# A change to a kernel

A Trainium2 kernel in raw Bass. Each change is traced through the code before it is run; then its result is given, and at the end why.

## The inputs

From the reference program:

~~~python
kernel_name = 'mk_perceiver_d2_seqx_r2_989c77'
~~~

The reference program's inputs, by name, type and shape:

~~~text
x: float32 [1, 512, 512]
ctx_1024: float32 [1, 8192, 512]
L0_xattn_W_Q: float32 [512, 512]
L0_xattn_b_Q: float32 [512]
L0_xattn_W_K: float32 [512, 512]
L0_xattn_b_K: float32 [512]
L0_xattn_W_V: float32 [512, 512]
L0_xattn_b_V: float32 [512]
L0_xattn_W_O: float32 [512, 512]
L0_xattn_b_O: float32 [512]
L0_attn_W_in: float32 [512, 512]
L0_attn_Kx: float32 [256, 1, 3]
L0_attn_Kz: float32 [256, 1, 3]
L0_attn_W_xproj: float32 [48, 256]
L0_attn_W_dt: float32 [256, 32]
L0_attn_b_dt: float32 [256]
L0_attn_A_log: float32 [256, 8]
L0_attn_D: float32 [256]
L0_attn_W_out: float32 [512, 512]
L0_ffn_wg: float32 [512, 8]
L0_ffn_W1: float32 [8, 512, 2048]
L0_ffn_b1: float32 [8, 2048]
L0_ffn_W2: float32 [8, 2048, 512]
L0_ffn_b2: float32 [8, 512]
L1_xattn_in_proj_weight: float32 [1536, 512]
L1_xattn_in_proj_bias: float32 [1536]
L1_xattn_out_w: float32 [512, 512]
L1_xattn_out_b: float32 [512]
L1_attn_Wq: float32 [512, 512]
L1_attn_Wk: float32 [512, 512]
L1_attn_Wv: float32 [512, 512]
L1_attn_Wb: float32 [512, 4]
L1_attn_conv_q: float32 [4, 512]
L1_attn_conv_k: float32 [4, 512]
L1_attn_conv_v: float32 [4, 512]
L1_attn_g_rms: float32 [128]
L1_attn_Wo: float32 [512, 512]
L1_attn_ln_g: float32 [512]
L1_attn_ln_b: float32 [512]
L1_ffn_router_w: float32 [8, 512]
L1_ffn_router_b: float32 [8]
L1_ffn_gate_w: float32 [8, 2048, 512]
L1_ffn_up_w: float32 [8, 2048, 512]
L1_ffn_down_w: float32 [8, 512, 2048]
~~~

## The kernel

This version passes the check below. Parts that the changes do not touch are left out, as marked.

~~~python
from contextlib import ExitStack
import concourse.bass as bass
from concourse import mybir
F32 = mybir.dt.float32
F32R = mybir.dt.float32r
I32 = mybir.dt.int32
U32 = mybir.dt.uint32
ALU = mybir.AluOpType
ACT = mybir.ActivationFunctionType
X = mybir.AxisListType.X
P = 128
TOK, D = 512, 512
TT, KD = TOK // P, D // P
# ... lines 14 to 17 left out
HEADS, DH = 16, 32
EPS = 1e-5
INNER, DSTATE, DTRANK = 256, 8, 32
DHEADS = 4
# ... lines 22 to 32 left out
    def up(self):
        self.total += self.unit
        return self.sem, self.unit
    def at(self, n):
        assert n > 0
        return self.sem, self.base + n * self.unit
# ... lines 39 to 41 left out
class Core:
# ... lines 43 to 46 left out
        self.psum = ctx.enter_context(nc.psum_tensor("psum", [P, 8, 512], F32))
        self.bank = [self.psum[:, b, :] for b in range(8)]
# ... lines 49 to 56 left out
    def signals(self, stage, names):
        return [self.semaphore(stage, n) for n in names.split()]
# ... lines 59 to 63 left out
        for engine in (self.pe, self.act, self.dve, self.pool, self.sp):
# ... lines 65 to 72 left out
class ProjectContext:
# ... lines 74 to 79 left out
    BESIDE = {"statistics": 9, "root": 10, "rows": 12, "turn": 16, "columns": 17, "query": (24, 28, 32, 36),
# ... lines 81 to 84 left out
        self.c, self.A, self.S, self.x, self.const, self.attention = c, A, S, x, const, attention
    def run(self):
        c, a = self.c, self.attention
        with ExitStack() as st:
# ... lines 89 to 94 left out
            self.nothing = c.sb(st, "nothing", [P, D], side="right")
            self.vrow = c.sb(st, "vrow", [P, HEADS, CHUNK // P, DH], side="right")
            self.w_high, self.w_low, self.ctx_high, self.ctx_low = c.signals(st, "w_high w_low ctx_high ctx_low")
            self.k_made, self.v_made, self.k_high, self.k_low, self.v_copied = c.signals(st, "k_made v_made k_high k_low v_copied")
            self.w_in = c.landings(st, "w_in_0 w_in_1 w_in_2 w_in_3")
            self.ctx_in, self.bias_in, self.x_in = c.landings(st, "ctx_in bias_in x_in")
            self.zeroed, = c.signals(st, "zeroed")
# ... lines 102 to 122 left out
        A, S, a = self.A, self.S, self.attention
# ... lines 124 to 182 left out
        w, cparts, bank, a = self.w, self.cparts, self.c.bank, self.attention
# ... lines 184 to 216 left out
    def on_act(self, act):
# ... lines 218 to 233 left out
        def beside(i):
            if i == self.BESIDE["root"]:
                a.norm.root_on_act(act)
            if i == self.BESIDE["columns"]:
# ... lines 238 to 246 left out
        for m in range(self.CHUNKS):
# ... lines 248 to 250 left out
            for b in range(KD):
# ... lines 252 to 255 left out
                act.activation(self.kparts[:, b, 0, :], self.c.bank[self.K_BANK + b % 2], ACT.Identity, bias=self.bk[:, l, b:b + 1]).then_inc(*self.k_high.up())
# ... lines 257 to 269 left out
    def on_dve(self, dve):
# ... lines 271 to 275 left out
        def beside(i):
# ... lines 277 to 279 left out
            if i == self.BESIDE["rows"]:
# ... lines 281 to 313 left out
class LateValues:
    ROOM, TILES, PRODUCTS = 4, CHUNK // P, 3 * KD
    def __init__(self, c, S, st, late, banks):
        self.c, self.S, self.late, self.banks = c, S, late, [c.bank[b] for b in banks]
# ... lines 318 to 321 left out
        self.made, self.copied = c.signals(st, "late_made late_copied")
    def hold_weights(self, st, side="left"):
        self.rows = self.c.sb(st, f"late_rows{self.late[0]}", [P, 2, HEADS, self.TILES, DH], side=side)
        self.w = self.c.sb(st, f"late_w{self.late[0]}", [P, 2, KD, D], F32R, side=side)
    def hold_context(self, st, side="left"):
# ... lines 327 to 334 left out
    def store(self, sp, i):
        sp.wait_ge(*self.copied.at((i + 1) * self.TILES))
        sp.dma_start(values_of_chunk(self.S, 1, ProjectContext.LATE[self.late[0] + i]), self.rows[:, i % 2].rearrange("p h t d -> p h (t d)")).then_inc(*self.out[i % 2].up())
# ... lines 338 to 351 left out
    def on_act(self, act, u):
# ... lines 353 to 356 left out
        act.copy(self.rows[:, i % 2, :, t, :], self.banks[u % 2].rearrange("p (h d) -> p h d", h=HEADS)).then_inc(*self.copied.up())
class Normalize:
    def __init__(self, c, st, x, name, banks=range(KD), left=True):
        self.c, self.x, self.left = c, x, left
        self.taken = 0 if left else TT
        self.rows = c.sb(st, name + "_rows", [P, TT, D])
        self.cols = c.sb(st, name + "_cols", [P, KD, TOK])
# ... lines 364 to 367 left out
        self.stat, self.root, self.row, self.turned, self.col = c.signals(st, f"{name}_stat {name}_root {name}_row {name}_turned {name}_col")
# ... lines 369 to 371 left out
    def statistics_on_dve(self, dve):
# ... lines 373 to 380 left out
        dve.tensor_scalar(self.std[:, :, 0], self.mv[:, :, 1], EPS, None, ALU.add).then_inc(*self.stat.up())
    def rows_on_dve(self, dve):
        dve.wait_ge(*self.root.at(1))
        dve.reciprocal(self.std[:, :, 0], self.std[:, :, 1]).then_inc(*self.stat.up())
        dve.wait_ge(*self.stat.at(self.taken + TT + 2))
        for t in range(TT):
            dve.tensor_scalar(self.rows[:, t, :], self.x[:, t, :], self.mv[:, t, 0:1], self.std[:, t, 0:1], ALU.subtract, ALU.mult).then_inc(*self.row.up())
# ... lines 388 to 390 left out
    def root_on_act(self, act):
        act.wait_ge(*self.stat.at(self.taken + TT + 1))
        act.activation(self.std[:, :, 1], self.std[:, :, 0], ACT.Sqrt).then_inc(*self.root.up())
    def columns_on_act(self, act):
        for t in range(TT):
            act.wait_ge(*self.turned.at(t + 1))
            act.copy(self.cols[:, :, t * P:(t + 1) * P], self.banks[t].rearrange("p (k n) -> p k n", k=KD)).then_inc(*self.col.up())
    def on_pe(self, pe):
        for t in range(TT):
            pe.wait_ge(*self.row.at(t + 1))
            for k in range(KD):
                last = pe.transpose(self.banks[t][:, k * P:(k + 1) * P], self.rows[:, t, k * P:(k + 1) * P], self.c.ident[:])
# ... lines 403 to 409 left out
class CrossAttention:
# ... lines 411 to 426 left out
    def __init__(self, c, A, S, x, l, late=None):
        self.c, self.A, self.S, self.x, self.l, self.late = c, A, S, x, l, late
# ... lines 429 to 445 left out
    def hold(self, st):
# ... lines 447 to 463 left out
        self.q_made, self.q_f, self.q_high, self.q_low = c.signals(st, "q_made q_f q_high q_low")
        self.first, self.first_read, self.columns, self.negated, self.ones_row = c.signals(st, "first_scores first_read maxima_columns maxima_negated ones_row")
# ... lines 466 to 469 left out
        self.norm = Normalize(c, st, self.x, f"ln_a{l}", banks, left=l == 1)
# ... lines 471 to 497 left out
    def run(self):
        c, l = self.c, self.l
        with ExitStack() as st:
# ... lines 501 to 510 left out
            self.rows = c.sb(st, f"head_rows{l}", [P, TT, D])
            self.at = c.sb(st, f"heads{l}", [P, KD, TOK])
            self.wo_in, = c.landings(st, "wo_in")
            self.second, self.second_half, self.exp, self.half = c.signals(st, "second_scores second_half exp_done exp_half")
            self.sum_pool, self.sum_dve, self.weighed, self.taken = c.signals(st, "sum_by_pool sum_by_dve block_weighed partial_taken")
            self.folded, self.inverse, self.finished, self.biased = c.signals(st, "head_folded total_inverse head_finished head_biased")
            self.at_turned, self.at_copied, self.out_made, self.out_added = c.signals(st, "at_turned at_copied out_made out_added")
# ... lines 518 to 525 left out
        for at, which in ((0, 0), (1, 1), (2, 0)):
# ... lines 527 to 531 left out
        for at, which in ((0, 0), (1, 0), (2, 1)):
# ... lines 533 to 565 left out
    def query_on_pe(self, pe, b):
# ... lines 567 to 569 left out
        linear_t(pe, self.q_banks[b], self.wq, self.norm.cols, b).then_inc(*self.q_made.up())
# ... lines 571 to 587 left out
    def ones_on_act(self, act, s, part):
        act.copy(self.ks[s][part][3 * DH:self.KROWS, :], self.c.ones[3 * DH:self.KROWS, 0:1].to_broadcast([1, self.PART])).then_inc(*self.ones_row.up())
# ... lines 590 to 624 left out
        part, at = divmod(keys, self.PART)
# ... lines 626 to 632 left out
    def first_on_dve(self, dve, k):
# ... lines 634 to 636 left out
        if i == self.UNITS - 1:
            dve.wait_ge(*self.first_read.at(k + 1))
            dve.tensor_reduce(self.col_max[:], self.maxima[:, h % 2], X, ALU.max).then_inc(*self.columns.up())
            if h > 1:
                dve.wait_ge(*self.row_in[h % 2].at(TT * (h // 2)))
            dve.wait_ge(*self.columns.at(h + 1))
            dve.tensor_scalar(self.neg_max[:, h % 2, :], self.col_max[:], -1.0, None, ALU.mult).then_inc(*self.negated.up())
    def on_pe(self, pe):
        c, ks, qs, vs, pt, bank = self.c, self.ks, self.qs, self.vs, self.pt, self.c.bank
# ... lines 646 to 709 left out
        def turn_heads(k):
            pe.wait_ge(*self.biased.at((k + 1) * HEADS // KD))
            b = k if k < self.EARLY_OUT else self.SECOND_BANK + 1
            for t in range(TT):
                last = pe.transpose(bank[b][:, t * P:(t + 1) * P], self.rows[:, t, k * P:(k + 1) * P], c.ident[:])
# ... lines 715 to 789 left out
    def on_dve(self, dve):
        bank = self.c.bank
        def finish_head(h):
            folded = bank[self.OUT_BANK][:, 0:TT * (DH + 1)].rearrange("p (t d) -> p t d", t=TT)
            dve.wait_ge(*self.folded.at(h + 1))
            dve.reciprocal(self.total[:, :, None], folded[:, :, DH:DH + 1]).then_inc(*self.inverse.up())
            dve.wait_ge(*self.inverse.at(h + 1))
            rows = self.rows[:, :, h * DH:(h + 1) * DH]
            dve.tensor_tensor(rows, folded[:, :, 0:DH], self.total[:, :, None].to_broadcast([P, TT, DH]), ALU.mult).then_inc(*self.finished.up())
# ... lines 799 to 801 left out
            dve.tensor_tensor(rows, rows, self.bv[:, None, h * DH:(h + 1) * DH].to_broadcast([P, TT, DH]), ALU.add).then_inc(*self.biased.up())
# ... lines 803 to 833 left out
class SelectiveScan:
# ... lines 835 to 838 left out
        self.c, self.A, self.S, self.x = c, A, S, x
    def run(self):
        c, CB = self.c, self.CB
        with ExitStack() as st:
# ... lines 843 to 848 left out
            self.summed = c.sb(st, "conv_sum", [P, KD, TOK])
# ... lines 850 to 865 left out
            self.edge, self.h_made, self.h_copied, self.tap, self.silued = c.signals(st, "edge h_made h_copied conv_tap silued")
            self.proj_made, self.dt_copied, self.bc_done, self.dt_made = c.signals(st, "proj_made dt_copied bc_done dt_made")
            self.soft_in, self.soft_abs, self.soft_act, self.soft_out, self.clipped = c.signals(st, "soft_in soft_abs soft_act soft_out clipped")
            self.decayed, = c.signals(st, "decayed")
            self.bc_out, self.term_in = c.landings(st, "bc_out_0 bc_out_1"), c.landings(st, "term_in_0 term_in_1")
            self.step, self.scanned, self.weighed, self.added = c.signals(st, "scan_step scanned state_weighed state_added")
            self.y_made, self.out_made, self.x_added = c.signals(st, "y_made scan_out_made scan_x_added")
# ... lines 873 to 903 left out
    def on_pe(self, pe):
        c, CB, bank = self.c, self.CB, self.c.bank
# ... lines 906 to 908 left out
        for b in range(KD):
            linear_t(pe, bank[b], self.w_in, self.norm.cols, b).then_inc(*self.h_made.up())
        pe.wait_ge(*self.chan_in.at(2))
        pe.wait_ge(*self.silued.at(CB))
# ... lines 913 to 929 left out
        pe.wait_ge(*self.silued.at(KD))
# ... lines 931 to 942 left out
    def on_act(self, act):
        c, CB, bank = self.c, self.CB, self.c.bank
        self.norm.on_act(act)
        def silu(b):
            act.wait_ge(*self.tap.at((b + 1) * self.TAPS))
            act.activation(self.conv[:, b, :], self.summed[:, b, :], ACT.Silu).then_inc(*self.silued.up())
# ... lines 949 to 957 left out
        for which in range(2):
            act.activation(self.bc[:, which, :], bank[5 + which][0:DSTATE, :], ACT.Tanh, scale=(-1.0, 1.0)[which]).then_inc(*self.bc_done.up())
        act.wait_ge(*self.soft_abs.at(1))
        act.activation(self.soft_tmp[:], self.soft_tmp[:], ACT.Exp, scale=-1.0).then_inc(*self.soft_act.up())
        act.wait_ge(*self.soft_act.at(1))
        act.activation(self.soft_tmp[:], self.soft_tmp[:], ACT.Ln, bias=1.0).then_inc(*self.soft_act.up())
        def decays(i):
            if i >= self.RING:
                act.wait_ge(*self.scanned.at(i - self.RING + 1))
            act.activation(self.decay[:, i % self.RING, :], self.delta[i % CB], ACT.Exp, scale=self.rate[:, i % CB, i // CB:i // CB + 1]).then_inc(*self.decayed.up())
# ... lines 968 to 972 left out
    def on_dve(self, dve):
        c, CB, bank, chan = self.c, self.CB, self.c.bank, self.chan
# ... lines 975 to 980 left out
        for b in range(KD):
            dve.wait_ge(*self.h_copied.at(b + 1))
            dve.tensor_scalar(self.summed[:, b, :], self.padded[:, b, 0:TOK], chan[:, b, 0:1], None, ALU.mult).then_inc(*self.tap.up())
            for j in range(1, self.TAPS):
                dve.wait_ge(*self.tap.at(self.TAPS * b + j))
                dve.scalar_tensor_tensor(self.summed[:, b, :], self.padded[:, b, j:j + TOK], chan[:, b, j:j + 1], self.summed[:, b, :], ALU.mult, ALU.add).then_inc(*self.tap.up())
# ... lines 987 to 1005 left out
        dve.wait_ge(*self.silued.at(KD))
# ... lines 1007 to 1029 left out
class Router:
    def __init__(self, c, st, l, norm, wr, br):
        n = f"route{l}_"
        self.c, self.norm, self.wr, self.br = c, norm, wr, br
# ... lines 1034 to 1040 left out
        self.scored, self.logit, self.top, self.indexed, self.hot_made = c.signals(st, f"{n}scored {n}logit {n}top {n}indexed {n}hot")
        self.chosen_made, self.counted, self.rank_made = c.signals(st, f"{n}chosen {n}counted {n}rank")
    def scores_on_pe(self, pe):
        pe.wait_ge(*self.norm.col.at(KD))
        for t in range(TT):
            for k in range(KD):
                last = pe.matmul(self.c.bank[4][:, t * EXPERTS:(t + 1) * EXPERTS], self.norm.cols[:, k, t * P:(t + 1) * P], self.wr[:, k, :], start=k == 0, stop=k == KD - 1)
# ... lines 1048 to 1057 left out
    def best_on_dve(self, dve):
# ... lines 1059 to 1069 left out
        dve.tensor_tensor(self.hot[:], self.c.iota[:, None, None, 0:EXPERTS].to_broadcast([P, TT, 2, EXPERTS]),
                          self.indexf[:, :, 0:2, None].to_broadcast([P, TT, 2, EXPERTS]), ALU.is_equal).then_inc(*self.hot_made.up())
# ... lines 1072 to 1077 left out
class Experts:
# ... lines 1079 to 1081 left out
    def __init__(self, c, A, S, x, l, out=None):
        self.c, self.A, self.S, self.x, self.l, self.out = c, A, S, x, l, out
# ... lines 1084 to 1087 left out
    def run(self):
        c, l = self.c, self.l
        with ExitStack() as st:
# ... lines 1091 to 1127 left out
            self.zeroed, self.plan, self.exped, self.slot_made, self.rows_known = c.signals(st, "zeroed plan exped slot_made rows_known")
            self.high, self.low = c.signals(st, "piece_high piece_low")
            self.x_turned, self.xg_high, self.xg_low = c.signals(st, "x_turned xg_high xg_low")
            self.used, self.silu, self.h_done, self.h_turned, self.gelu, self.ht_high, self.ht_low = c.signals(st, "piece_used silu_done h_done h_turned gelu_done ht_high ht_low")
            self.y_done, self.x_added = c.signals(st, "y_done x_added")
            self.first_ranked, self.selected = c.signals(st, "first_ranked selected")
            self.placed, self.spread_made, self.spread_turned, self.spread_copied, self.last_made = c.signals(st, "placed spread_made spread_turned spread_copied last_made")
# ... lines 1135 to 1189 left out
    def plan_top1_on_dve(self, dve):
# ... lines 1191 to 1205 left out
        dve.reciprocal(weight, total).then_inc(*plan.up())
# ... lines 1207 to 1210 left out
        dve.tensor_tensor(prod[:], hot, self.c.iota[:, None, 0:EXPERTS].to_broadcast([P, TT, EXPERTS]), ALU.mult).then_inc(*plan.up())
# ... lines 1212 to 1225 left out
    def plan_top2_on_dve(self, dve):
# ... lines 1227 to 1240 left out
        dve.reciprocal(w1, w2).then_inc(*plan.up())
# ... lines 1242 to 1259 left out
        dve.tensor_tensor(prod[:], prod[:], more[:, None, :].to_broadcast([P, TT, EXPERTS]), ALU.mult).then_inc(*plan.up())
        dve.tensor_tensor(self.chosen[:], router.rank[:], own[:, None, :].to_broadcast([P, TT, EXPERTS]), ALU.add).then_inc(*plan.up())
# ... lines 1262 to 1274 left out
        dve.tensor_tensor(self.owner[:], end[0:1, None, :].to_broadcast([1, MORE1, EXPERTS]),
                          c.iota[0:1, 0:MORE1, None].to_broadcast([1, MORE1, EXPERTS]), ALU.is_le).then_inc(*plan.up())
# ... lines 1277 to 1317 left out
    def on_pool(self, pool):
        pool.wait_ge(*self.norm.row.at(TT))
        for n in range(self.choices):
            pool.wait_ge(*self.rows_known.at(n + 1))
            for t in range(TT):
                pool.indirect_dma_start(self.S["x_slots"], bass.IndirectOffsetOnAxis(ap=self.row_of[:, n, t:t + 1], axis=0), self.norm.rows[:, t, :], None).then_inc(*self.x_sent.up())
# ... lines 1324 to 1329 left out
    def back(self, t, n):
        return (self.norm.rows[:, t, :], self.norm.cols[:, t, :])[n]
    def on_pe(self, pe):
        c, bank, ht, cut, JB = self.c, self.c.bank, self.ht, self.cut, self.JB
        def select_x():
            pe.wait_ge(*self.selected.at(TT))
            for k in range(KD):
                for t in range(TT):
                    last = pe.matmul(bank[self.X_BANK][:, k * P:(k + 1) * P], self.norm.rows[:, t, k * P:(k + 1) * P], self.select[:, t, :], start=t == 0, stop=t == TT - 1)
# ... lines 1339 to 1410 left out
        bank, JB, last_piece = self.c.bank, self.JB, self.tiles * self.pieces
# ... lines 1412 to 1461 left out
        bank, JB, last_piece = self.c.bank, self.JB, self.tiles * self.pieces
# ... lines 1463 to 1483 left out
            dve.tensor_tensor(to, source, high.bitcast(F32), ALU.subtract).then_inc(*self.ht_low.up())
        def add_back():
            for t in range(TT):
                dve.wait_ge(*self.y_back[t].at(self.choices))
                for n in range(self.choices):
                    if n:
                        dve.wait_ge(*self.x_added.at(t * self.choices + n))
                    dve.scalar_tensor_tensor(self.x[:, t, :], self.back(t, n), self.gate[n][:, t:t + 1], self.x[:, t, :], ALU.mult, ALU.add).then_inc(*self.x_added.up())
        for g in range(self.EARLY_LOWS, self.AHEAD):
            low(g)
        x_low(0)
        for j in range(self.tiles):
            g, per = j * self.pieces + self.AHEAD, self.pieces // FB - 1
            if j + 1 == self.SPREAD_TILE:
                self.spread_last_on_dve(dve)
            for fb in range(FB):
                for i in range(per):
                    low(g + per * fb + i)
                leave_hidden(j, fb)
                if fb:
                    leave_turned(j, fb - 1)
            for db in range(FB):
                low(g + self.pieces - FB + db)
                if db == 0:
                    leave_turned(j, FB - 1)
                if db == 1 and j + 1 < self.tiles:
                    x_low(j + 1)
            if not self.two:
                if j > 1:
                    dve.wait_ge(*self.y_out[j % 2].at(j // 2))
                if j + 1 == self.tiles:
                    add_back()
                dve.wait_ge(*self.used.at((j + 1) * self.pieces))
                dve.wait_ge(*self.bias2_in[j % 2].at(j // 2 + 1))
                dve.tensor_tensor(self.yrow[:, j % 2, :], bank[self.OUT_BANK], self.bias2[:, j % 2, :], ALU.add).then_inc(*self.y_done.up())
        if self.two:
            add_back()
        for t in range(TT):
            dve.wait_ge(*self.last_made.at(t + 1))
            dve.wait_ge(*self.x_added.at((t + 1) * self.choices))
            dve.tensor_tensor(self.x[:, t, :], self.x[:, t, :], bank[t], ALU.add).then_inc(*self.x_added.up())
            if not self.two:
                dve.wait_ge(*self.x_added.at(TT * self.choices + t + 1))
                leave_statistics(self.c, dve, self.x, t)
def over_heads(mask):
    return mask[:, None, :].to_broadcast([P, DHEADS, P])
def heads_of(bank):
    return bank.rearrange("p (h n) -> p h n", h=DHEADS)
def flat(a):
    return a.rearrange("p h n -> p (h n)")
class DeltaRule:
    STEPS = (LEVELS - 1) * TT
    def __init__(self, c, A, x):
        self.c, self.A, self.x = c, A, x
    def run(self):
        c = self.c
        with ExitStack() as st:
            self.w = [c.sb(st, "dw_" + n, [P, KD, D]) for n in "qkvo"]
            self.wb = c.sb(st, "dw_b", [P, KD, DHEADS])
            self.taps = c.sb(st, "taps", [P, 3, KD, CONV])
            self.g_rms = c.sb(st, "g_rms", [P, 1])
            self.ln = c.sb(st, "ln_gb", [P, 2, D])
            self.padded = c.sb(st, "dpadded", [P, 2, TOK + CONV - 1])
            self.feat = [c.sb(st, "feat_" + n, [P, DHEADS, TOK]) for n in "qkv"]
            self.conv = c.sb(st, "dconv", [P, 2, TOK])
            self.square = c.sb(st, "dsquare", [P, 2, TOK])
            self.beta = c.sb(st, "beta", [P, TT, DHEADS])
            self.lengths = c.sb(st, "lengths", [P, 2 * DHEADS * TT])
            self.diag = c.sb(st, "diag", [P, 2, TT, P])
            self.below, self.below_t, self.inv, self.inv_t, self.qk, self.vrow, self.krow = (
                c.sb(st, n, [P, TT, DHEADS, P]) for n in ("d_below", "d_below_t", "d_inv", "d_inv_t", "d_qk", "d_vrow", "d_krow"))
            self.prod = c.sb(st, "d_prod", [P, 2, DHEADS, P])
            self.state = c.sb(st, "d_state", [P, 2, DHEADS, P])
            self.rhs = c.sb(st, "d_rhs", [P, DHEADS, P])
            self.u = c.sb(st, "d_u", [P, 2, DHEADS, P])
            self.o = c.sb(st, "d_o", [P, TT, DHEADS, P])
            self.rms = c.sb(st, "d_rms_of", [P, 2, TT, DHEADS])
            self.stats = c.sb(st, "y_stats", [P, TT, 6])
            self.mv = c.sb(st, "y_mv", [P, TT, 2])
            self.std = c.sb(st, "y_std", [P, TT, 2])
            self.norm = Normalize(c, st, self.x, "ln_d")
            self.w_in = c.landings(st, "dq_in dk_in dv_in do_in")
            self.small_in, = c.landings(st, "small_in")
            self.zeroed, self.x_biased, self.made, self.copied, self.tap, self.silued = c.signals(st, "zeroed x_biased feat_made feat_copied d_tap d_silued")
            self.squared, self.summed, self.beta_made, self.beta_done = c.signals(st, "squared summed beta_made beta_done")
            self.length, self.rooted, self.diag_made, self.spread, self.unit = c.signals(st, "length rooted diag_made length_spread unit")
            self.gram_made, self.below_done, self.qk_made, self.qk_done = c.signals(st, "gram_made below_done qk_made qk_done")
            self.v_turned, self.v_done, self.k_turned, self.k_done, self.b_turned, self.b_done = c.signals(st, "v_turned v_done k_turned k_done b_turned b_done")
# ... lines 1572 to 1578 stand in the diff
            self.features_on_act(c.act)
            self.features_on_pe(c.pe)
            self.features_on_pool(c.pool)
            self.inverse_on_dve(c.dve)
            self.inverse_on_act(c.act)
            self.inverse_on_pe(c.pe)
            self.inverse_on_pool(c.pool)
            self.chunks_on_dve(c.dve)
            self.chunks_on_act(c.act)
            self.chunks_on_pe(c.pe)
            self.chunks_on_pool(c.pool)
            self.output_on_pe(c.pe)
            self.output_on_act(c.act)
            self.output_on_dve(c.dve)
            c.barrier()
    def loads(self, sp):
        for to, n, landed in zip(self.w, "qkvo", self.w_in):
            sp.dma_start(to[:], self.A["d_w" + n]).then_inc(*landed.up())
        sp.dma_start(self.taps[:], self.A["d_taps"]).then_inc(*self.small_in.up())
        sp.dma_start(self.wb[:], self.A["d_wb"]).then_inc(*self.small_in.up())
        sp.dma_start(self.g_rms[:], self.A["d_rms"]).then_inc(*self.small_in.up())
        sp.dma_start(self.ln[:, 0, :], self.A["d_lng"].partition_broadcast(P)).then_inc(*self.small_in.up())
        sp.dma_start(self.ln[:, 1, :], self.A["d_lnb"].partition_broadcast(P)).then_inc(*self.small_in.up())
    def four(self, pe, bank, lhs, rhs):
        for h in range(DHEADS):
            last = pe.matmul(bank[:, h * P:(h + 1) * P], lhs(h), rhs(h), start=True, stop=True)
        return last
    def four_transposes(self, pe, bank, of):
        for h in range(DHEADS):
            last = pe.transpose(bank[:, h * P:(h + 1) * P], of(h), self.c.ident[:])
        return last
    def features_on_pe(self, pe):
        bank, cols = self.c.bank, self.norm.cols
        def sum_squares(n):
            pe.wait_ge(*self.squared.at(n + 1))
            for t in range(TT):
                last = pe.matmul(bank[4][:, n * TT + t:n * TT + t + 1], self.square[:, n % 2, t * P:(t + 1) * P], self.c.ones[:, 0:1], start=True, stop=True)
            last.then_inc(*self.summed.up())
        self.norm.on_pe(pe)
        pe.wait_ge(*self.norm.col.at(KD))
        for n in range(3 * DHEADS):
            if n % DHEADS == 0:
                pe.wait_ge(*self.w_in[n // DHEADS].at(1))
            if n > 1:
                pe.wait_ge(*self.copied.at(n - 1))
            linear_t(pe, bank[n % 2], self.w[n // DHEADS], cols, n % DHEADS).then_inc(*self.made.up())
            if 2 < n < 2 * DHEADS + 3:
                sum_squares(n - 3)
        pe.wait_ge(*self.small_in.at(5))
        for t in range(TT):
            for k in range(KD):
                last = pe.matmul(bank[5][:, t * DHEADS:(t + 1) * DHEADS], cols[:, k, t * P:(t + 1) * P], self.wb[:, k, :], start=k == 0, stop=k == KD - 1)
        last.then_inc(*self.beta_made.up())
        for m in range(2 * DHEADS):
            pe.wait_ge(*self.diag_made.at(m + 1))
            if m > 1:
                pe.wait_ge(*self.unit.at(m - 1))
            pe.matmul(bank[6 + m % 2], self.c.ones[:], self.diag[:, m % 2].rearrange("p t n -> p (t n)"), start=True, stop=True).then_inc(*self.spread.up())
    def features_on_act(self, act):
        bank = self.c.bank
        def silu(n):
            act.wait_ge(*self.tap.at(CONV * (n + 1)))
            act.activation(self.feat[n // DHEADS][:, n % DHEADS, :], self.conv[:, n % 2, :], ACT.Silu).then_inc(*self.silued.up())
        act.wait_ge(*self.zeroed.at(1))
        self.norm.on_act(act)
        for n in range(3 * DHEADS):
            act.wait_ge(*self.made.at(n + 1))
            if n > 1:
                act.wait_ge(*self.tap.at(CONV * (n - 1)))
# ... lines 1648 to 1658 stand in the diff
        self.norm.on_dve(dve)
        dve.wait_ge(*self.small_in.at(5))
        for n in range(3 * DHEADS):
            i, b, r = n // DHEADS, n % DHEADS, n % 2
            dve.wait_ge(*self.copied.at(n + 1))
            if n > 1:
                dve.wait_ge(*self.silued.at(n - 1))
            dve.tensor_scalar(self.conv[:, r, :], self.padded[:, r, 0:TOK], taps[:, i, b, 0:1], None, ALU.mult).then_inc(*self.tap.up())
# ... lines 1667 to 1674 stand in the diff
            of = self.feat[n // DHEADS][:, n % DHEADS, :]
            dve.wait_ge(*self.spread.at(m + 1))
            dve.tensor_tensor(of, of, bank[6 + m % 2], ALU.mult).then_inc(*self.unit.up())
    def features_on_pool(self, pool):
        pool.wait_ge(*self.norm.row.at(TT))
        pool.wait_ge(*self.small_in.at(5))
        for t in range(TT):
            pool.tensor_tensor(self.x[:, t, :], self.x[:, t, :], self.ln[:, 1, :], ALU.add).then_inc(*self.x_biased.up())
        for n in range(2 * DHEADS):
            of = self.feat[n // DHEADS][:, n % DHEADS, :]
            pool.wait_ge(*self.silued.at(n + 1))
            if n > 1:
                pool.wait_ge(*self.summed.at(n - 1))
            pool.tensor_tensor(self.square[:, n % 2, :], of, of, ALU.mult).then_inc(*self.squared.up())
        pool.wait_ge(*self.length.at(2))
        for m, n in enumerate([*range(DHEADS, 2 * DHEADS), *range(DHEADS)]):
            if m > 1:
                pool.wait_ge(*self.spread.at(m - 1))
            pool.tensor_tensor(self.diag[:, m % 2], self.c.ident[:, None, :].to_broadcast([P, TT, P]),
                               self.lengths[:, n * TT:(n + 1) * TT, None].to_broadcast([P, TT, P]), ALU.mult).then_inc(*self.diag_made.up())
    def inverse_on_pe(self, pe):
        c, bank = self.c, self.c.bank
        q, k, v = self.feat
        def gram(t):
            at = slice(t * P, (t + 1) * P)
# ... lines 1700 to 1706 stand in the diff
        for t in range(TT):
            at = slice(t * P, (t + 1) * P)
            if t:
                pe.wait_ge(*self.qk_done.at(t))
# ... lines 1711 to 1716 stand in the diff
            pe.wait_ge(*self.below_done.at(DHEADS * (t + 1)))
            if t > 1:
                pe.wait_ge(*self.b_done.at(t - 1))
            self.four_transposes(pe, bank[5 + t % 2], lambda h: self.below[:, t, h, :]).then_inc(*self.b_turned.up())
            if t + 2 < TT:
                gram(t + 2)
        def first_product(i):
            t = i % TT
            pe.wait_ge(*self.masked.at(i + 1))
            if i < TT:
                pe.wait_ge(*self.inv_begun.at(2 * (t + 1)))
                pe.wait_ge(*self.inv_t_begun.at(2 * (t + 1)))
            else:
                pe.wait_ge(*self.inv_done.at(i - TT + 1))
                pe.wait_ge(*self.inv_t_done.at(i - TT + 1))
            if i > 1:
                pe.wait_ge(*self.first_copied.at(i - 1))
            self.four(pe, bank[i % 2], lambda h: self.diag[:, i % 2, h, :], lambda h: self.inv[:, t, h, :]).then_inc(*self.first.up())
        def second_products(i):
            t, r, b = i % TT, i % 2, 2 + 2 * (i % 3)
            pe.wait_ge(*self.first_copied.at(i + 1))
            if i < 3:
                pe.wait_ge(*self.k_done.at(TT))
                pe.wait_ge(*self.b_done.at(TT))
                pe.wait_ge(*self.qk_done.at(TT))
            else:
                pe.wait_ge(*self.inv_t_done.at(i - 2))
            last = self.four(pe, bank[b + 1], lambda h: self.prod[:, r, h, :], lambda h: self.inv_t[:, t, h, :])
            if i < self.STEPS - TT:
                last = self.four(pe, bank[b], lambda h: self.inv_t[:, t, h, :], lambda h: self.prod[:, r, h, :])
            last.then_inc(*self.second.up())
        first_product(0)
        for i in range(1, self.STEPS):
            first_product(i)
            second_products(i - 1)
        second_products(self.STEPS - 1)
    def inverse_on_act(self, act):
        bank = self.c.bank
        for t in range(TT):
            act.wait_ge(*self.v_turned.at(t + 1))
            act.copy(flat(self.vrow[:, t]), bank[3]).then_inc(*self.v_done.up())
            act.wait_ge(*self.k_turned.at(t + 1))
            act.copy(flat(self.krow[:, t]), bank[4]).then_inc(*self.k_done.up())
            act.wait_ge(*self.b_turned.at(t + 1))
            act.copy(flat(self.below_t[:, t]), bank[5 + t % 2]).then_inc(*self.b_done.up())
        for i in range(self.STEPS):
            act.wait_ge(*self.first.at(i + 1))
            act.copy(flat(self.prod[:, i % 2]), bank[i % 2]).then_inc(*self.first_copied.up())
    def inverse_on_dve(self, dve):
        c, bank = self.c, self.c.bank
# ... lines 1767 to 1773 left out
        for t in range(TT):
            dve.wait_ge(*self.qk_made.at(t + 1))
            dve.tensor_tensor(self.qk[:, t], heads_of(bank[2]), over_heads(c.upto), ALU.mult).then_inc(*self.qk_done.up())
# ... lines 1777 to 1786 left out
        def subtract_products(i):
            t, b = i % TT, 2 + 2 * (i % 3)
            dve.wait_ge(*self.second.at(i + 1))
            if i < TT:
                dve.wait_ge(*self.inv_begun.at(2 * (t + 1)))
                dve.wait_ge(*self.inv_t_begun.at(2 * (t + 1)))
            else:
                dve.wait_ge(*self.inv_t_done.at(i - TT + 1))
            if i < self.STEPS - TT:
                dve.tensor_tensor(self.inv[:, t], self.inv[:, t], heads_of(bank[b]), ALU.subtract).then_inc(*self.inv_done.up())
            dve.tensor_tensor(self.inv_t[:, t], self.inv_t[:, t], heads_of(bank[b + 1]), ALU.subtract).then_inc(*self.inv_t_done.up())
        mask_level(0)
        mask_level(1)
        for i in range(1, self.STEPS):
            if i + 1 < self.STEPS:
                mask_level(i + 1)
            subtract_products(i - 1)
        subtract_products(self.STEPS - 1)
    def inverse_on_pool(self, pool):
        for t in range(TT):
            pool.wait_ge(*self.below_done.at(DHEADS * (t + 1)))
            pool.tensor_tensor(self.inv[:, t], self.below[:, t], over_heads(self.c.level0), ALU.mult).then_inc(*self.inv_begun.up())
            pool.wait_ge(*self.inv_begun.at(2 * t + 1))
            pool.tensor_tensor(self.inv[:, t], over_heads(self.c.ident), self.inv[:, t], ALU.subtract).then_inc(*self.inv_begun.up())
    def chunks_on_pe(self, pe):
        bank = self.c.bank
        q, k, v = self.feat
        def chunk_output(t):
            at, b = slice(t * P, (t + 1) * P), bank[4 + t % 2]
            if t > 1:
                pe.wait_ge(*self.o_done.at(t - 1))
            for h in range(DHEADS):
                pe.matmul(b[:, h * P:(h + 1) * P], q[:, h, at], self.state[:, t % 2, h, :], start=True, stop=False)
                last = pe.matmul(b[:, h * P:(h + 1) * P], self.qk[:, t, h, :], self.u[:, t % 2, h, :], start=False, stop=True)
            last.then_inc(*self.o_made.up())
        for t in range(TT):
            at, s = slice(t * P, (t + 1) * P), t % 2
            pe.wait_ge(*self.state_done.at(t + 1))
            self.four(pe, bank[0], lambda h: k[:, h, at], lambda h: self.state[:, s, h, :]).then_inc(*self.ks_made.up())
            if t:
                chunk_output(t - 1)
            pe.wait_ge(*self.rhs_done.at(2 * (t + 1)))
            pe.wait_ge(*self.inv_t_done.at(self.STEPS - TT + t + 1))
            self.four(pe, bank[1], lambda h: self.inv_t[:, t, h, :], lambda h: self.rhs[:, h, :]).then_inc(*self.u_made.up())
            pe.wait_ge(*self.u_done.at(t + 1))
            if t + 1 < TT:
                self.four(pe, bank[2], lambda h: self.krow[:, t, h, :], lambda h: self.u[:, s, h, :]).then_inc(*self.kv_made.up())
        chunk_output(TT - 1)
    def chunks_on_act(self, act):
        bank = self.c.bank
# ... lines 1837 to 1853 stand in the diff
            dve.wait_ge(*self.ks_made.at(t + 1))
            dve.wait_ge(*self.v_done.at(t + 1))
            dve.tensor_tensor(self.rhs[:], self.vrow[:, t], heads_of(bank[0]), ALU.subtract).then_inc(*self.rhs_done.up())
            dve.wait_ge(*self.rhs_done.at(2 * t + 1))
            dve.tensor_tensor(self.rhs[:], self.rhs[:], self.beta[:, t, :, None].to_broadcast([P, DHEADS, P]), ALU.mult).then_inc(*self.rhs_done.up())
            if t + 1 < TT:
                dve.wait_ge(*self.kv_made.at(t + 1))
                dve.wait_ge(*self.state_done.at(t + 1))
# ... lines 1862 to 1868 stand in the diff
            pool.tensor_tensor(self.qk[:, t], self.o[:, t], self.o[:, t], ALU.mult).then_inc(*self.o_squared.up())
    def output_on_pe(self, pe):
        bank, cols = self.c.bank, self.norm.cols
        pe.wait_ge(*self.w_in[3].at(1))
        for t in range(TT):
            pe.wait_ge(*self.scaled.at(t + 1))
            self.four_transposes(pe, bank[4 + t], lambda h: self.o[:, t, h, :]).then_inc(*self.o_turned.up())
        for t in range(TT):
            pe.wait_ge(*self.columns.at(t + 1))
            for h in range(DHEADS):
# ... lines 1879 to 1886 stand in the diff
            act.activation(self.norm.cols[:, :, t * P:(t + 1) * P], heads_of(self.c.bank[4 + t]), ACT.Identity, scale=self.g_rms[:, 0:1]).then_inc(*self.columns.up())
        for t in range(TT):
# ... lines 1889 to 1902 stand in the diff
            dve.tensor_tensor(y[:, t, :], y[:, t, :], self.c.bank[t], ALU.add).then_inc(*self.y_step.up())
            dve.wait_ge(*self.y_step.at(5 * t + 1))
            dve.bn_stats(self.stats[:, t, :], y[:, t, :]).then_inc(*self.y_step.up())
            dve.wait_ge(*self.y_step.at(5 * t + 2))
            dve.bn_aggr(self.mv[:, t, :], self.stats[:, t, :]).then_inc(*self.y_step.up())
            dve.wait_ge(*self.y_step.at(5 * t + 3))
            dve.tensor_scalar(self.std[:, t, 0:1], self.mv[:, t, 1:2], EPS, None, ALU.add).then_inc(*self.y_step.up())
            dve.scalar_tensor_tensor(y[:, t, :], y[:, t, :], self.mv[:, t, 0:1], ln[:, 0, :], ALU.subtract, ALU.mult).then_inc(*self.y_norm.up())
            dve.wait_ge(*self.y_root.at(t + 1))
            dve.reciprocal(self.std[:, t, 0:1], self.std[:, t, 1:2]).then_inc(*self.y_step.up())
            dve.wait_ge(*self.y_step.at(5 * t + 5))
            dve.wait_ge(*self.y_norm.at(2 * t + 1))
            dve.scalar_tensor_tensor(x[:, t, :], y[:, t, :], self.std[:, t, 0:1], x[:, t, :], ALU.mult, ALU.add).then_inc(*self.y_norm.up())
            dve.wait_ge(*self.y_norm.at(2 * t + 2))
            leave_statistics(self.c, dve, x, t)
def perceiver(nc, A, out):
    with ExitStack() as ctx:
        c = Core(nc, ctx)
        scratch = {
            "k": nc.dram_tensor("k_parts", [2, 2, D, KEYS], F32, kind="Internal").ap(),
            "v": nc.dram_tensor("v_heads", [2, HEADS, P, KT, DH], F32, kind="Internal").ap(),
            "x_slots": nc.dram_tensor("x_slots", [TILES1 * P, D], F32, kind="Internal").ap(),
            "y_slots": nc.dram_tensor("y_slots", [TILES1 * P, D], F32, kind="Internal").ap(),
            "late_context": nc.dram_tensor("late_context", [len(ProjectContext.LATE) * (CHUNK // P), P, 2 * KD * P], F32, kind="Internal").ap(),
            "late_weights": nc.dram_tensor("late_weights", [2, P, KD * D], F32, kind="Internal").ap(),
            "bc": nc.dram_tensor("bc_rows", [2, DSTATE, TOK], F32, kind="Internal").ap(),
            "q": nc.dram_tensor("q_parts", [2, 2, D, TOK], F32, kind="Internal").ap(),
        }
        x = c.sb(ctx, "x_rows", [P, TT, D])
        c.row_stats = c.sb(ctx, "row_stats", [P, TT, 6])
        const = c.sb(ctx, "constants", [P, CONST_COLS])
        c.ident, c.ones, c.iota, c.upto, c.lower, c.level0, c.fold, c.spare = (
            const[:, CONST_AT[n][0]:CONST_AT[n][1]] for n in ("ident", "ones", "iota", "upto", "lower", "level0", "fold", "spare"))
        c.level_t = [const[:, CONST_AT["level_t"][0] + k * P:CONST_AT["level_t"][0] + (k + 1) * P] for k in range(LEVELS)]
        with ExitStack() as st:
            attention = CrossAttention(c, A, scratch, x, 0)
            attention.hold(st)
            ProjectContext(c, A, scratch, x, const, attention).run()
            attention.run()
        SelectiveScan(c, A, scratch, x).run()
        Experts(c, A, scratch, x, 0).run()
        with ExitStack() as st:
            late = LateValues(c, scratch, st, (4, 6), (4, 5))
            attention = CrossAttention(c, A, scratch, x, 1, late)
            attention.hold(st)
            attention.hold_keys()
            with ExitStack() as place:
                late.hold_weights(place, "right")
                late.hold_context(place, "right")
# ... lines 1952 to 1970 left out
def arrange(np, x, ctx_1024, **w):
    def rows(a, k=None):
# ... lines 1973 to 1982 left out
    A = {
# ... lines 1984 to 1986 left out
        "wq": np.stack([rows(w["L0_xattn_W_Q"]), rows(ipw[0:D].T)]),
        "wk": np.stack([rows(w["L0_xattn_W_K"]), rows(ipw[D:2 * D].T)]),
        "wv": np.stack([rows(w["L0_xattn_W_V"]), rows(ipw[2 * D:].T)]),
        "wo": np.stack([rows(w["L0_xattn_W_O"]), rows(w["L1_xattn_out_w"].T)]),
# ... lines 1991 to 1994 left out
        "w_in": rows(w["L0_attn_W_in"].T),
        "w_out": rows(w["L0_attn_W_out"].T),
        "w_xproj": rows(w["L0_attn_W_xproj"].T),
        "w_dt": w["L0_attn_W_dt"].T,
        "chan": np.concatenate([
            rows(np.concatenate([w["L0_attn_Kx"], w["L0_attn_Kz"]]).reshape(D, 3)),
            rows(np.concatenate([w["L0_attn_b_dt"]] * 2).reshape(D, 1)),
            rows(np.concatenate([w["L0_attn_D"]] * 2).reshape(D, 1)),
            rows(np.concatenate([w["L0_attn_A_log"]] * 2))], 2),
        "moe0_router": rows(w["L0_ffn_wg"]),
# ... lines 2005 to 2007 left out
        "d_wq": rows(w["L1_attn_Wq"]), "d_wk": rows(w["L1_attn_Wk"]), "d_wv": rows(w["L1_attn_Wv"]),
        "d_wo": rows(w["L1_attn_Wo"]), "d_wb": rows(w["L1_attn_Wb"]),
        "d_taps": np.stack([rows(w["L1_attn_conv_" + n].T) for n in "qkv"], 1),
        "d_rms": w["L1_attn_g_rms"].reshape(P, 1),
        "d_lng": w["L1_attn_ln_g"], "d_lnb": w["L1_attn_ln_b"],
        "moe1_router": rows(w["L1_ffn_router_w"].T),
# ... lines 2014 to 2028 left out
~~~

## The check

Each version is built for the chip and then run in the instruction-level simulator with its race detector on. The run must end, and the outputs must be finite and agree with the reference within bounds. A version can fail by a data race, a semaphore race, a deadlock, NaN or inf, wrong values, a read of memory that it has not written, or a refusal by the build. The simulator fills memory that was never written with NaN and refuses most reads of bytes that still belong to an earlier tile.

## Change 1, to the kernel above

~~~diff
--- before.py
+++ after.py
@@ -1572,7 +1572,7 @@
             self.inv_begun, self.inv_t_begun, self.masked, self.first = c.signals(st, "inv_begun inv_t_begun masked first_product")
             self.first_copied, self.second, self.inv_done, self.inv_t_done = c.signals(st, "first_copied second_product inv_done inv_t_done")
             self.ks_made, self.rhs_done, self.u_made, self.u_done, self.kv_made, self.state_done = c.signals(st, "ks_made rhs_done u_made u_done kv_made state_done")
-            self.o_made, self.o_done, self.o_squared, self.rms_step, self.rms_root = c.signals(st, "o_made o_done o_squared rms_step rms_root")
+            self.o_made, self.o_done, self.o_squared, self.rms_step, self.rms_root, self.rms_inverse = c.signals(st, "o_made o_done o_squared rms_step rms_root rms_inverse")
             self.scaled, self.o_turned, self.columns, self.y_made, self.y_step, self.y_root, self.y_norm = c.signals(st, "scaled o_turned o_columns y_made y_step y_root y_norm")
             self.loads(c.sp)
             self.features_on_dve(c.dve)
@@ -1648,11 +1648,11 @@
             act.copy(self.padded[:, n % 2, CONV - 1:], bank[n % 2]).then_inc(*self.copied.up())
             if n:
                 silu(n - 1)
+        act.wait_ge(*self.length.at(1))
+        act.activation(self.lengths[:], self.lengths[:], ACT.Sqrt).then_inc(*self.rooted.up())
         silu(3 * DHEADS - 1)
         act.wait_ge(*self.beta_made.at(1))
         act.activation(self.beta[:], bank[5][:, 0:TT * DHEADS].rearrange("p (t h) -> p t h", t=TT), ACT.Sigmoid).then_inc(*self.beta_done.up())
-        act.wait_ge(*self.length.at(1))
-        act.activation(self.lengths[:], self.lengths[:], ACT.Sqrt).then_inc(*self.rooted.up())
     def features_on_dve(self, dve):
         bank, taps = self.c.bank, self.taps
         dve.memset(self.padded[:, :, 0:CONV - 1], 0.0).then_inc(*self.zeroed.up())
@@ -1667,8 +1667,9 @@
             for j in range(1, CONV):
                 dve.wait_ge(*self.tap.at(CONV * n + j))
                 dve.scalar_tensor_tensor(self.conv[:, r, :], self.padded[:, r, j:j + TOK], taps[:, i, b, j:j + 1], self.conv[:, r, :], ALU.mult, ALU.add).then_inc(*self.tap.up())
-        dve.wait_ge(*self.summed.at(2 * DHEADS))
-        dve.tensor_scalar(self.lengths[:], bank[4][:, 0:2 * DHEADS * TT], 1e-6, None, ALU.add).then_inc(*self.length.up())
+            if n + 2 == 3 * DHEADS:
+                dve.wait_ge(*self.summed.at(2 * DHEADS))
+                dve.tensor_scalar(self.lengths[:], bank[4][:, 0:2 * DHEADS * TT], 1e-6, None, ALU.add).then_inc(*self.length.up())
         dve.wait_ge(*self.rooted.at(1))
         dve.reciprocal(self.lengths[:], self.lengths[:]).then_inc(*self.length.up())
         for m, n in enumerate([*range(DHEADS, 2 * DHEADS), *range(DHEADS)]):
@@ -1700,7 +1701,6 @@
             if t > 1:
                 pe.wait_ge(*self.below_done.at(DHEADS * (t - 1)))
             self.four(pe, bank[t % 2], lambda h: k[:, h, at], lambda h: k[:, h, at]).then_inc(*self.gram_made.up())
-        pe.wait_ge(*self.silued.at(3 * DHEADS))
         pe.wait_ge(*self.unit.at(DHEADS))
         gram(0)
         gram(1)
@@ -1711,6 +1711,7 @@
                 pe.wait_ge(*self.k_done.at(t))
             else:
                 pe.wait_ge(*self.unit.at(2 * DHEADS))
+                pe.wait_ge(*self.silued.at(3 * DHEADS))
             self.four(pe, bank[2], lambda h: k[:, h, at], lambda h: q[:, h, at]).then_inc(*self.qk_made.up())
             self.four_transposes(pe, bank[3], lambda h: v[:, h, at]).then_inc(*self.v_turned.up())
             self.four_transposes(pe, bank[4], lambda h: k[:, h, at]).then_inc(*self.k_turned.up())
@@ -1837,17 +1838,31 @@
         def chunk_output(t):
             act.wait_ge(*self.o_made.at(t + 1))
             act.copy(flat(self.o[:, t]), bank[4 + t % 2]).then_inc(*self.o_done.up())
+        def root(t):
+            act.wait_ge(*self.rms_step.at(2 * t + 2))
+            act.activation(self.rms[:, 1, t], self.rms[:, 0, t], ACT.Sqrt).then_inc(*self.rms_root.up())
         for t in range(TT):
             if t:
                 chunk_output(t - 1)
             act.wait_ge(*self.u_made.at(t + 1))
             act.copy(flat(self.u[:, t % 2]), bank[1]).then_inc(*self.u_done.up())
+            if t > 1:
+                root(t - 2)
         chunk_output(TT - 1)
+        root(TT - 2)
+        root(TT - 1)
     def chunks_on_dve(self, dve):
         bank = self.c.bank
         def mean_square(t):
             dve.wait_ge(*self.o_squared.at(t + 1))
             dve.tensor_reduce(self.rms[:, 0, t], self.qk[:, t], X, ALU.add).then_inc(*self.rms_step.up())
+            dve.wait_ge(*self.rms_step.at(2 * t + 1))
+            dve.tensor_scalar(self.rms[:, 0, t], self.rms[:, 0, t], 1.0 / P, EPS, ALU.mult, ALU.add).then_inc(*self.rms_step.up())
+        def scale(t):
+            dve.wait_ge(*self.rms_root.at(t + 1))
+            dve.reciprocal(self.rms[:, 0, t], self.rms[:, 1, t]).then_inc(*self.rms_inverse.up())
+            dve.wait_ge(*self.rms_inverse.at(t + 1))
+            dve.tensor_tensor(self.o[:, t], self.o[:, t], self.rms[:, 0, t, :, None].to_broadcast([P, DHEADS, P]), ALU.mult).then_inc(*self.scaled.up())
         dve.memset(flat(self.state[:, 0]), 0.0).then_inc(*self.state_done.up())
         for t in range(TT):
             s = t % 2
@@ -1862,7 +1877,12 @@
                 dve.tensor_tensor(self.state[:, 1 - s], self.state[:, s], heads_of(bank[2]), ALU.add).then_inc(*self.state_done.up())
             if t:
                 mean_square(t - 1)
+            if t > 2:
+                scale(t - 3)
+        scale(TT - 3)
+        scale(TT - 2)
         mean_square(TT - 1)
+        scale(TT - 1)
     def chunks_on_pool(self, pool):
         for t in range(TT):
             pool.wait_ge(*self.o_done.at(t + 1))
@@ -1879,8 +1899,6 @@
                 last = pe.matmul(bank[t], cols[:, h, t * P:(t + 1) * P], self.w[3][:, h, :], start=h == 0, stop=h == DHEADS - 1)
             last.then_inc(*self.y_made.up())
     def output_on_act(self, act):
-        act.wait_ge(*self.rms_step.at(TT + 1))
-        act.activation(self.rms[:, 1], self.rms[:, 0], ACT.Sqrt).then_inc(*self.rms_root.up())
         act.wait_ge(*self.small_in.at(5))
         for t in range(TT):
             act.wait_ge(*self.o_turned.at(t + 1))
@@ -1889,14 +1907,7 @@
             act.wait_ge(*self.y_step.at(5 * t + 4))
             act.activation(self.std[:, t, 1:2], self.std[:, t, 0:1], ACT.Sqrt).then_inc(*self.y_root.up())
     def output_on_dve(self, dve):
-        rms, y, x, ln = self.rms, self.norm.rows, self.x, self.ln
-        dve.wait_ge(*self.rms_step.at(TT))
-        dve.tensor_scalar(rms[:, 0], rms[:, 0], 1.0 / P, EPS, ALU.mult, ALU.add).then_inc(*self.rms_step.up())
-        dve.wait_ge(*self.rms_root.at(1))
-        dve.reciprocal(rms[:, 0], rms[:, 1]).then_inc(*self.rms_step.up())
-        dve.wait_ge(*self.rms_step.at(TT + 2))
-        for t in range(TT):
-            dve.tensor_tensor(self.o[:, t], self.o[:, t], rms[:, 0, t, :, None].to_broadcast([P, DHEADS, P]), ALU.mult).then_inc(*self.scaled.up())
+        y, x, ln = self.norm.rows, self.x, self.ln
         dve.wait_ge(*self.x_biased.at(TT))
         for t in range(TT):
             dve.wait_ge(*self.y_made.at(t + 1))
~~~

### Trace

1. The diff, hunk by hunk.
 - Signals: adds `rms_inverse`.
 - Features on ACT: the Sqrt of `lengths` moves ahead of `silu(11)` and the beta Sigmoid (bank 5).
 - Features on DVE: the `lengths` add from bank 4 moves into the loop at n = 10.
 - `inverse_on_pe`: the `silued.at(12)` wait leaves the place before `gram(0)` and goes to the t = 0 branch before the qk products.
 - `chunks_on_act`: adds `root(t)` per chunk, touching `rms` and `rms_root`.
 - `chunks_on_dve`: `mean_square` gets a second step, and `scale(t)` is added, touching `rms`, `o`, `rms_inverse` and `scaled`.
 - `output_on_act` and `output_on_dve`: the batch root, reciprocal and scaling go, together with the waits `rms_step.at(TT)`, `rms_step.at(TT + 1)`, `rms_root.at(1)` and `rms_step.at(TT + 2)`.

2. Does the early length step deadlock? At n = 10 DVE issues taps up to 44, then waits `summed.at(8)`. PE issues `sum_squares(7)` at n = 10, after the linear that needs `copied.at(9)`. Pool's eighth square needs `silued.at(8)` and `summed.at(6)`. ACT issues `silu(7)` at its n = 8. None of these needs DVE's n = 11. ACT copies n = 11 on `made.at(12)` and `tap.at(40)`, runs `silu(10)` on tap 44, then waits `length.at(1)`. DVE's n = 11 needs `copied.at(12)` and `silued.at(10)`, both ahead of the Sqrt on ACT. It runs through.

3. Bank 4 under the moved read: the last sums write columns 28..31, counted by `summed` 8. PE next uses banks 0 and 1, then 5, then 6 and 7. Its next write to bank 4 is the k transpose, behind `unit.at(8)`, which DVE issues after the waits on `rooted` and `spread`. The reciprocal waits `rooted.at(1)` and Pool waits `length.at(2)`. The in-place use of `lengths` is ordered.

4. What did the removed `silued.at(12)` protect before `gram`? Gram reads k heads and writes banks 0 and 1. `unit.at(4)` covers n = 4..7, which are the k heads. Banks 0 and 1 were last read by ACT's copies n = 10 and 11, and DVE waited `copied.at(12)` before any `unit` instruction. The v transposes follow `pe.wait_ge(*self.silued.at(3 * DHEADS))` in the t = 0 branch. The q heads are under `unit.at(8)`.

5. The old ACT order put beta before `rooted`, so DVE's wait on `rooted` also covered beta. Now it does not. The first users of `beta` and the wait on `beta_done` fall in lines 1767 to 1773, left out. Whether `beta_done` is awaited there cannot be told. The bank 5 reuse at t = 0, behind `below_done.at(4)`, rests on the same unseen lines.

6. Chunk phase, counts. `mean_square(t)` raises `rms_step` to 2t+1 and then 2t+2, only from DVE. `root(t)` waits for 2t+2. `scale(t)` waits `rms_root.at(t + 1)`, then `rms_inverse.at(t + 1)`. The order of the roots is 0, 1, 2, 3 and the order of the scales is 0 (in the loop at t = 3), 1, 2, 3 (after it). Slices `rms[:, 0, t]` are separate per t. The reciprocal overwrites row 0 after ACT's root has read it.

7. Deadlock in the chunk phase?
 - `root(0)` at ACT t = 2 needs `rms_step` 2, from DVE t = 1.
 - That needs `o_squared.at(1)`, which comes from ACT's `chunk_output(0)` at t = 1.
 - `root(1)` at ACT t = 3 needs step 4, from DVE t = 2. That needs `kv_made.at(3)`, hence `u_done` 3, issued before `root(0)`, and `o_done` 2, from ACT t = 2.
 - `root(2)` comes after `chunk_output(3)` and needs step 6, from DVE t = 3, which needs `o_done` 3, from ACT t = 3.
 - `scale(2)` waits `root(2)`, and then `mean_square(3)` runs and feeds `root(3)`.
 No cycle.

8. `o[:, t]` itself: Pool reads it for the square, `o_squared` is awaited by `mean_square(t)`, and `scale(t)` follows. ACT's write precedes Pool's read through `o_done`. PE's transposes wait `scaled.at(t + 1)`. The `qk` scratch is written by Pool after `o_done(t + 1)`, so after PE's `o_made`. This memory is ordered.

9. What did the removed batch give the PSUM banks? Formerly the first `scaled` came after `rms_step.at(TT)`, so after `o_squared` 4 and `o_done` 4: every ACT read of banks 4 and 5 was over. Now the transposes go to `bank[4 + t]` on only `scaled.at(t + 1)`.
 - t = 0 writes bank 4. Its last reader is ACT's `chunk_output(2)`, `o_done` 3. `scale(0)` is issued on DVE after `mean_square(2)`, which waited `o_squared.at(3)` and thus `o_done` 3. That one holds.

10. t = 1 writes bank 5. The last chunk output on PE has t = 3, `bank[4 + t % 2]` = bank 5. ACT reads it with `act.copy(flat(self.o[:, t]), bank[4 + t % 2])`, giving `o_done` 4. PE's transposes of `o[1]` wait `scaled.at(2)`. That comes from `scale(1)`, on DVE straight after the loop, which waits `rms_root.at(2)`. This is ACT's `root(1)`, issued inside the loop at t = 3, before the final `chunk_output(TT - 1)`. DVE's latest earlier wait on Pool is `o_squared.at(3)`, so `o_done` 3. No chain leads from `o_done` 4 to `scaled` 2.

11. Does PE hold such a wait itself? `chunk_output(3)` on PE waits `o_done.at(2)` and increments `o_made`. `output_on_pe` waits `w_in[3].at(1)`, then `scaled.at(1)`, then `scaled.at(2)`. None is `o_done.at(4)`. So once `o_made` 4 is up, ACT's copy of bank 5 and PE's transposes into the same bank, all 128 partitions and 512 columns, are unordered. Under the Trainium skill's "PSUM — Partial Sum Buffer", TensorE writing a bank and quadrant while ScalarE reads it is a collision, and the hardware does not arbitrate. If PE came first, `o[3]` would hold transposed data of chunk 1.

12. Remaining banks: t = 2 and 3 write banks 6 and 7, last read by DVE's subtractions, behind `inv_t_done`, which PE waited for. Final products write bank t. Bank 1's last reader is ACT's `u` copy, `u_done.at(4)`, awaited by PE. Bank 0 was read by DVE before `rhs_done.at(8)`. These hold.

13. Weighing: the bank 5 pair is unordered on every schedule, from fully printed lines. The beta order is only possible, resting on unseen lines. Wrong values would be a consequence of the race on some timings. The forecast is a data race on PSUM bank 5 between ACT's last `chunk_output` copy and PE's transposes at t = 1.

Verdict before the run: it fails with a data race (chance of passing: 4 in 100).

### Result

The version failed with a data race.

~~~text
PsumBankConflict: PSUM bank conflict (core 0): PE WRITE(psum) and the earlier Activation READ(psum) both use PSUM bank 5, partitions 0-31, and nothing orders them: the earlier instruction is Activation instruction #2208 and engine PE is only synchronized with Activation instructions through #2207.
Prior Instruction I-31321 : ACT TensorCopy wait:S[o_made_79]>=4 out=[dt.float32@d_o_set+1536:[[2048, 128], [1, 512]]] in=[dt.float32@psum_set+2560:[[4096, 128], [1, 512]]]  update:S[o_done_80]++1
Current Instruction I-31435 :  PE Matmult wait:S[scaled_85]>=2 out=[dt.float32@psum_set+2560:[[4096, 128], [1, 128]]] in=[dt.float32@constants_set:[[1701, 128], [1, 128]], dt.float32@d_o_set+512:[[2048, 128], [1, 128]]] start_tensor_calc=True stop_tensor_calc=True is_transpose=True tile_size=(128, 128) tile_position=(0, 0) 
~~~

## Trying a fix

Steps 10 and 11 found it: PE's I-31435, waiting `scaled` 2, writes bank 5 while ACT's I-31321 (#2208, `o_made` 4) may still read it; PE is synchronized through #2207 only. PE needs `o_done.at(TT)` before the t = 1 transposes. There, `scaled` and the t = 0 overlap stay early.

~~~diff
--- before.py
+++ after.py
@@ -1893,4 +1893,6 @@
         for t in range(TT):
             pe.wait_ge(*self.scaled.at(t + 1))
+            if t == 1:
+                pe.wait_ge(*self.o_done.at(TT))
             self.four_transposes(pe, bank[4 + t], lambda h: self.o[:, t, h, :]).then_inc(*self.o_turned.up())
         for t in range(TT):
~~~

`o_done` 4 is raised by the very copy that reads bank 5, so the transposes now follow it. PE issues `chunk_output(3)` before this wait and ACT's copy needs only `o_made` 4, so no cycle arises. Bank 4 is held by `o_done` 3 through `scaled` 1; banks 6 and 7 by `inv_t_done`. What remains is a fault hidden later in the output phase, which the printed lines do not show; a pass is likely. Chance of passing: 91 in 100.

The patched version passed the check.

The pass shows that `pe.wait_ge(*self.o_done.at(TT))` orders bank 5, and that no second fault showed; the patched version was not run on a chip. It cures the fault and gives up the overlap of the t = 1 transposes with ACT's last copy. The forecast's "needs only `o_made` 4" leaves out that ACT passes `root(1)` first. PE's `scaled` 2 already implies that. The same wait on DVE before `scale(TT - 3)`, which raises `scaled` 2, would also serve.

## Why change 1 failed

In the original kernel every `scaled` followed `dve.wait_ge(*self.rms_step.at(TT))`. That required `o_squared` 4 and so `o_done` 4. The deciding rule is in the Trainium skill's "PSUM — Partial Sum Buffer": two engines on one bank and quadrant must be ordered. The chip does not arbitrate; it raises `PSUM_COLLISION`, and a colliding read mostly gets wrong data. So a run on a chip can go wrong if the accesses overlap (not run).

The trace in hindsight. Steps 10 and 11 decided it: no chain leads from `o_done` 4 to `scaled` 2, and PE has no such wait of its own.

Step 3 is false in "uses banks 0 and 1, then 5". After the last sum, the n = 11 linear writes `bank[n % 2]`, bank 1 alone, before bank 5. Bank 0 waits for `gram(0)`. The verdict is untouched.

Step 2's tap counts 44 and 40 take CONV as 4, a value not printed. The printed loops give 11 × CONV and 10 × CONV. Step 5 rested on left-out lines. The patched version keeps the moved Sqrt and beta order, and the check found no fault there.

To carry over. When a batch step between a producer loop and a consumer loop is split per tile, list what its last-tile wait also ordered. Then, for each PSUM bank or other memory that the consumer reuses, check that its earlier per-tile signal, or another wait ahead of the reuse, still follows the last access by another engine.
